# A change to a kernel

A Trainium2 kernel in raw Bass. Each change is traced through the code before it is run; then its result is given, and at the end why.

## The inputs

From the reference program:

~~~python
kernel_name = 'mk_seq_preln_d2_jaxref_r8_327f8a'
~~~

The reference program's inputs, by name, type and shape:

~~~text
L0_attn_h: float32 [4, 1024, 128]
L0_attn_W0: float32 [128, 384]
L0_attn_W1: float32 [128, 384]
L0_ffn_router_w: float32 [128, 8]
L0_ffn_router_b: float32 [8]
L0_ffn_W1: float32 [8, 128, 512]
L0_ffn_b1: float32 [8, 512]
L0_ffn_W2: float32 [8, 512, 128]
L0_ffn_b2: float32 [8, 128]
L1_attn_rms1_w: float32 [128]
L1_attn_rms2_w: float32 [128]
L1_attn_in_proj_w: float32 [512, 128]
L1_attn_conv_w: float32 [256, 4]
L1_attn_conv_b: float32 [256]
L1_attn_x_proj_w: float32 [40, 256]
L1_attn_dt_proj_w: float32 [256, 8]
L1_attn_dt_proj_b: float32 [256]
L1_attn_A_log: float32 [256, 16]
L1_attn_D_skip: float32 [256]
L1_attn_out_proj_w: float32 [128, 256]
L1_attn_fc1_w: float32 [256, 128]
L1_attn_fc1_b: float32 [256]
L1_attn_fc2_w: float32 [256, 256]
L1_attn_fc2_b: float32 [256]
L1_attn_fc3_w: float32 [128, 256]
L1_attn_fc3_b: float32 [128]
L1_ffn_wqkv: float32 [2, 128, 1536]
L1_ffn_q_scale: float32 [2, 64]
L1_ffn_k_scale: float32 [2, 64]
L1_ffn_wo: float32 [2, 512, 128]
L1_ffn_ln_g: float32 [2, 128]
L1_ffn_ln_b: float32 [2, 128]
L1_ffn_w1: float32 [2, 128, 682]
L1_ffn_b1: float32 [2, 682]
L1_ffn_w2: float32 [2, 341, 128]
L1_ffn_b2: float32 [2, 128]
~~~

## The kernel

This version passes the check below. Parts that the changes do not touch are left out, as marked.

~~~python
from contextlib import ExitStack
import numpy as np
import concourse.bass as bass
from concourse import mybir
F32 = mybir.dt.float32
BF16 = mybir.dt.bfloat16
U32 = mybir.dt.uint32
ACT = mybir.ActivationFunctionType
ALU = mybir.AluOpType
AX_X = mybir.AxisListType.X
P = 128
SEQS = 4
T = 1024
CH = 512
CHUNKS = T // CH
ALL = SEQS * T
EPS_LN = 1e-5
EPS_RMS = 1e-6
PRIME = 2
def done(t):
    return t + 1 + PRIME
def freed(t):
    return t - 1 + PRIME
def cols(t, width=CH):
    return bass.ds(t * width, width)
def steps(engine, step, count, tail):
    peeled = -(-tail // count)
    for b in range(peeled):
        for i in range(count):
            step(b, i, lambda lag: lag <= b * count + i)
    with engine.Fori(peeled, SEQS) as b:
        for i in range(count):
            step(b, i, lambda lag: True)
    for i in range(tail):
        step(SEQS + i // count, i % count, lambda lag: lag > i)
# ... lines 36 to 50 left out
def layer_norm(nc, mem, name, source, into, shifted=False, rms_into=None, loads=(), arriving=None):
# ... lines 52 to 57 left out
    with ExitStack() as ctx:
        def sb(what, shape):
            return ctx.enter_context(nc.sbuf_tensor(f"{name}_{what}", shape, F32))
# ... lines 61 to 65 left out
        bank = [ctx.enter_context(nc.psum_tensor(f"{name}_bank{n}", [P, CH], F32)) for n in range(8)]
# ... lines 67 to 108 left out
        def _(act):
# ... lines 110 to 112 left out
            with act.Fori(0, ALL // (AHEAD * CH)) as b:
                for m in range(AHEAD + 1):
# ... lines 115 to 118 left out
                    if m >= 1:
# ... lines 120 to 122 left out
                        if kinds == 2:
                            last = nc.scalar.activation(log[:, m - 1, 1], bank[AHEAD + m - 1][:], ACT.Ln,
                                                        scale=1.0 + EPS_RMS, bias=EPS_RMS * EPS_LN)
# ... lines 126 to 128 left out
                        nc.scalar.activation(rstd[:, m - 1], log[:, m - 1], ACT.Exp, scale=-0.5).then_inc(rooted, 1)
# ... lines 130 to 152 left out
def min_gru(nc, mem, dram):
    x = mem["x"]
    LAYERS = ((0, 0), (1, 2))
    with ExitStack() as ctx:
        def sb(name, shape, dt=F32):
            return ctx.enter_context(nc.sbuf_tensor(f"gru_{name}", shape, dt))
# ... lines 159 to 163 left out
        cand, update, keep, gate, value, scan, mix = (
            sb(name, [P, 2, 2, CH]) for name in "cand update keep gate value scan mix".split())
        bank = [[ctx.enter_context(nc.psum_tensor(f"gru_bank{layer}{g}", [P, CH], F32)) for g in range(3)]
                for layer in range(2)]
# ... lines 168 to 171 left out
        def prime(engine, names):
            for name in names.split():
                for layer in range(2):
                    engine.sem_inc(s[name][layer], PRIME)
        @block.tensor
        def _(pe):
            prime(pe, "gates")
            def step(b, k, live):
                for layer, lag in LAYERS:
                    if live(lag):
                        t = b * 2 + k - lag
                        if layer == 1:
                            pe.wait_ge(s["h"][0], done(t))
                        pe.wait_ge(s["fed"][layer], freed(t + 1))
                        pe.wait_ge(s["keep"][layer], freed(t + 1))
                        for g in range(3):
                            last = nc.tensor.matmul(bank[layer][g][:], w[:, layer, g], h[layer][:, cols(t)],
                                                    start=True, stop=True)
                        last.then_inc(s["gates"][layer], 1)
            steps(pe, step, CHUNKS, 3)
        @block.scalar
        def _(act):
            prime(act, "cand update gate keep")
            def step(b, k, live):
                for layer, lag in LAYERS:
                    if live(lag):
                        t = b * 2 + k - lag
                        act.wait_ge(s["gates"][layer], done(t))
                        act.wait_ge(s["h"][layer], freed(t))
                        for to, name, g, scale in ((cand, "cand", 0, 1.0), (update, "update", 1, 1.0),
                                                   (gate, "gate", 1, -1.0), (keep, "keep", 2, 1.0)):
                            nc.scalar.activation(to[:, layer, k], bank[layer][g][:], ACT.Sigmoid, scale=scale
                                                 ).then_inc(s[name][layer], 1)
            steps(act, step, CHUNKS, 3)
        @block.gpsimd
        def _(pool):
            prime(pool, "off")
            pool.sem_inc(x_done, PRIME)
            def step(b, k, live):
                if live(3):
                    t = b * 2 + k - 3
                    pool.wait_ge(s["h"][1], done(t))
                    nc.gpsimd.tensor_tensor(x[:, cols(t)], x[:, cols(t)], mix[:, 1, 1 - k], ALU.add
                                            ).then_inc(x_done, 1)
                for layer, lag in LAYERS:
                    if live(lag):
                        t = b * 2 + k - lag
                        pool.wait_ge(s["scan"][layer], done(t))
                        if layer == 0:
                            pool.wait_ge(s["h"][0], freed(t))
                        else:
                            pool.wait_ge(x_done, freed(t))
                        nc.gpsimd.tensor_tensor(mix[:, layer, k], scan[:, layer, k], h[layer][:, cols(t)],
                                                ALU.subtract).then_inc(s["off"][layer], 1)
            steps(pool, step, CHUNKS, 3)
        @block.vector
        def _(dve):
            prime(dve, "low fed value scan gated h")
            def step(b, k, live):
                scanned = [(layer, b * 2 + k - lag) for layer, lag in LAYERS if live(lag)]
                def feed(layer, t):
# ... lines 233 to 236 left out
                    nc.vector.scalar_tensor_tensor(value[:, layer, k], bank[layer][0][:], 0.0, cand[:, layer, k],
                                                   ALU.max, ALU.add).then_inc(s["fed"][layer], 1)
# ... lines 239 to 241 left out
                for layer, t in mixed:
                    dve.wait_ge(s["off"][layer], done(t))
                    dve.wait_ge(s["keep"][layer], done(t))
                    nc.vector.tensor_tensor(mix[:, layer, 1 - k], mix[:, layer, 1 - k], keep[:, layer, 1 - k],
                                            ALU.mult).then_inc(s["gated"][layer], 1)
                for layer, t in mixed:
                    dve.wait_ge(s["gated"][layer], done(t))
# ... lines 249 to 258 left out
                for layer, t in scanned:
                    dve.wait_ge(s["value"][layer], done(t))
                    dve.wait_ge(s["gate"][layer], done(t))
# ... lines 262 to 265 left out
                    nc.vector.tensor_tensor_scan(scan[:, layer, k], gate[:, layer, k], value[:, layer, k], start,
                                                 ALU.mult, ALU.add).then_inc(s["scan"][layer], 1)
# ... lines 268 to 280 left out
def experts(nc, mem, dram):
    x, mean, ident = mem["x"], mem["mean"], mem["ident"]
    with ExitStack() as ctx:
        def sb(name, shape, dt=F32):
            return ctx.enter_context(nc.sbuf_tensor(f"moe_{name}", shape, dt))
# ... lines 286 to 289 left out
        before = sb("before", [P, P])
# ... lines 291 to 333 left out
        bank = [ctx.enter_context(nc.psum_tensor(f"moe_bank{n}", [P, CH], F32)) for n in range(8)]
        s = dict(zip(MOE.split(), semaphores(ctx, nc, "moe", MOE)))
# ... lines 336 to 342 left out
        def _(sp):
# ... lines 344 to 356 left out
            for n in range(2 * PAIRS):
                if n >= 2:
                    sp.wait_ge(s["columns_turned"], n - 1 + PRIME)
# ... lines 360 to 370 left out
        def _(pe):
            for name in "logits turned columns_turned up down".split():
                pe.sem_inc(s[name], PRIME)
# ... lines 374 to 436 left out
        def _(act):
            for name in "columns act out".split():
                act.sem_inc(s[name], PRIME)
            act.preload_act_table_set("gelu_and_others")
            with act.Fori(0, PAIRS) as b:
                def result(g):
                    act.wait_ge(s["down"], done(b * 2 * GROUP + g * GROUP + GROUP - 1))
                    act.wait_ge(s["emptied"], freed(b * 2 + g))
                    nc.scalar.activation(out_rows[:, g], bank[4 + g][:].rearrange("p (j d) -> p j d", j=GROUP),
                                         ACT.Copy).then_inc(s["out"], 1)
                for g in range(2):
                    act.wait_ge(s["columns_turned"], done(b * 2 + g))
                    nc.scalar.activation(columns[:, g], bank[g][:], ACT.Copy).then_inc(s["columns"], 1)
# ... lines 450 to 461 left out
        def _(pool):
            pool.sem_inc(s["emptied"], PRIME)
# ... lines 464 to 470 left out
            for n in range(BLOCKS):
                g, j = divmod(n, GROUP)
                if j == 0:
                    pool.wait_ge(s["owned"], g + 1)
                    pool.wait_ge(s["out"], g + 1 + PRIME)
# ... lines 476 to 483 left out
        def _(dve):
            for name in "biased best same preferred first chosen rows picked".split():
                dve.sem_inc(s[name], PRIME)
# ... lines 487 to 492 left out
            with dve.Fori(0, SEQS) as b:
# ... lines 494 to 519 left out
                for k in range(2):
                    t = b * 2 + k
                    dve.wait_ge(s["first"], done(t))
                    nc.vector.tensor_tensor(chosen[:, bass.ds(t * 4, 4)], logits[:, k],
                                            best[:, k].unsqueeze(2).broadcast_to([P, 4, E]), ALU.is_equal
                                            ).then_inc(s["chosen"], 1)
                for k in range(2):
                    t = b * 2 + k
                    dve.wait_ge(s["turned"], done(t))
                    nc.vector.tensor_scalar(rows[:, bass.ds(t * 4, 4), 0:P],
                                            bank[6 + k][:].rearrange("p (j d) -> p j d", j=4), 1.0, None, ALU.mult
# ... lines 531 to 538 left out
            nc.vector.tensor_tensor_scan(flat(running), going[:], flat(total), 0.0, ALU.mult, ALU.add
# ... lines 540 to 542 left out
            nc.vector.tensor_tensor(further[:], running[:, :, TOKEN_TILES - 1:].broadcast_to([P, E, TOKEN_TILES]),
                                    index[:, 0:TOKEN_TILES].unsqueeze(1).broadcast_to([P, E, TOKEN_TILES]), ALU.is_gt
                                    ).then_inc(s["further"], 1)
            dve.wait_ge(s["further"], 1)
            nc.vector.tensor_reduce(blocks[:], further[:], AX_X, ALU.add).then_inc(s["blocks"], 1)
            dve.wait_ge(s["blocks"], 1)
            nc.vector.tensor_tensor_scan(ends[:], going[:, 1:1 + E], blocks[:], 0.0, ALU.mult, ALU.add
# ... lines 550 to 554 left out
            nc.vector.tensor_tensor(ahead[:], ahead[:], base[:].unsqueeze(2).broadcast_to([P, E, TOKEN_TILES]),
                                    ALU.add).then_inc(s["based"], 1)
            dve.wait_ge(s["based"], 1)
            dve.wait_ge(s["ranked"], 1)
            nc.vector.scalar_tensor_tensor(ahead[:], ahead[:], float(P), by_expert(bank[0][:, 0:TOKEN_TILES * E]),
                                           ALU.mult, ALU.add).then_inc(s["slot"], 1)
            dve.wait_ge(s["slot"], 1)
            nc.vector.tensor_tensor(ahead[:], ahead[:], chosen[:].rearrange("p t e -> p e t"), ALU.mult
                                    ).then_inc(s["slot"], 1)
            dve.wait_ge(s["slot"], 2)
            nc.vector.tensor_reduce(own_slot[:], ahead[:].rearrange("p e t -> p t e"), AX_X, ALU.add
# ... lines 566 to 568 left out
            nc.vector.tensor_tensor(passed[:], index[0:1].unsqueeze(2).broadcast_to([1, BLOCKS, E]),
                                    ends[0:1].unsqueeze(1).broadcast_to([1, BLOCKS, E]), ALU.is_ge
                                    ).then_inc(s["expert_no"], 1)
            dve.wait_ge(s["expert_no"], 1)
            nc.vector.tensor_reduce(expert_no[:], passed[:], AX_X, ALU.add).then_inc(s["expert_no"], 1)
# ... lines 574 to 580 left out
            with dve.Fori(0, PAIRS) as b:
                for m in range(2 * GROUP):
                    i = b * 2 * GROUP + m
                    half = m % 4
                    if m % GROUP == 0:
# ... lines 586 to 588 left out
                        nc.vector.scalar_tensor_tensor(spare[:, g], slot_rows[:, g, :, P], float(ALL),
                                                       slots_before[:, own], ALU.is_ge, ALU.mult
                                                       ).then_inc(s["spare"], 1)
                        dve.wait_ge(s["spare"], b * 2 + g + 1)
                        nc.vector.tensor_tensor(owners[:, own], slot_rows[:, g, :, P], spare[:, g], ALU.add
                                                ).then_inc(s["owned"], 1)
                    dve.wait_ge(s["up"], freed(i))
                    e = dve.value_load(block_expert[0:1, bass.ds(i, 1)], min_val=0, max_val=E - 1)
                    nc.vector.tensor_copy(w1_now[:, half], w1[:, bass.ds(e, 1)])
                    nc.vector.tensor_copy(b1_now[:, half], b1[:, bass.ds(e, 1)])
                    nc.vector.tensor_copy(b2_now[:, half], b2[:, bass.ds(e, 1)])
                    nc.vector.tensor_copy(w2_now[:, half], w2[:, bass.ds(e, 1)]).then_inc(s["picked"], 1)
            for t in range(2 * SEQS):
                dve.wait_ge(s["back"], t + 1)
# ... lines 603 to 615 stand in the diff
        dt = sb("dt", [P, 2, ALL])
        x0 = dt[:, 0]
        in_w = sb("in_w", [P, 4 * P])
        dbc_w = sb("dbc_w", [P, 2, P])
        dt_w = sb("dt_w", [40, 2 * P])
        out_w = sb("out_w", [P, 2, P])
        pick = sb("pick", [P, 2 * STATES, P], BF16)
        rms_w = sb("rms_w", [P, 1])
        conv_w = sb("conv_w", [P, 2, 4])
# ... lines 625 to 630 stand in the diff
            (in_w, "in_w"), (dbc_w, "dbc_w"), (out_w, "out_w"), (pick, "pick"), (rms_w, "rms1"),
            (conv_w, "conv_w"), (conv_b, "conv_b"), (dt_b, "dt_b"), (skip, "skip"), (a_log, "a_log"))]
            + [(dt_w[32:40], dram["dt_w"])])
        u = sb("u", [P, 2, ALL])
        z = sb("z", [P, 2, ALL])
# ... lines 636 to 648 stand in the diff
        rest = dtu[:, 0]
        size = seen
        bank = [ctx.enter_context(nc.psum_tensor(f"ssm_bank{n}", [P, CH], F32)) for n in range(8)]
        s = dict(zip(SSM.split(), semaphores(ctx, nc, "ssm", SSM)))
        block = ctx.enter_context(nc.Block())
        @block.tensor
        def _(pe):
            for name in "uz dbc dtraw b c y out".split():
                pe.sem_inc(s[name], PRIME)
            pe.wait_ge(s["folded"], 1)
            with pe.Fori(0, SEQS) as b:
# ... lines 660 to 668 left out
            with pe.Fori(0, SEQS) as b:
                for k in range(2):
                    t = b * 2 + k
                    pe.wait_ge(s["rest1"], freed(t))
# ... lines 673 to 675 left out
                    last.then_inc(s["dbc"], 1)
                for k in range(2):
                    t = b * 2 + k
                    pe.wait_ge(s["dt_low"], done(t))
                    pe.wait_ge(s["over"], freed(t))
                    for half in range(2):
                        last = nc.tensor.matmul(bank[2 + 2 * k + half][:], dt_w[32:40, half * P:(half + 1) * P],
                                                dt_low[:, k][0:8], start=True, stop=True)
                    last.then_inc(s["dtraw"], 1)
            pe.wait_ge(s["parts"], done(2 * SEQS - 1))
            pe.wait_ge(s["over"], done(2 * SEQS - 1))
            def step(b, m, live):
# ... lines 688 to 721 stand in the diff
            act.preload_act_table_set("silu_and_others")
            act.wait_ge(s["zeroed"], 1)
            def step(b, k, live):
                t = b * 2 + k
                if live(0):
                    act.wait_ge(s["uz"], done(t))
                    act.wait_ge(s["conv"], freed(t))
                    act.wait_ge(s["raw"], freed(t + 1))
                    if k == 1:
                        nc.scalar.activation(raw[1][:, :, 0:3], raw[0][:, :, CH:CH + 3], ACT.Copy)
                    for half in range(2):
                        last = nc.scalar.activation(raw[k][:, half, 3:3 + CH], bank[4 * k + half][:], ACT.Copy)
                    last.then_inc(s["raw"], 1)
                    act.wait_ge(s["u"], freed(t))
                    for half in range(2):
                        last = nc.scalar.activation(conv[:, k, half], bank[4 * k + half][:], ACT.Identity,
                                                    scale=conv_w[:, half, 3:4], bias=conv_b[:, half:half + 1])
                    last.then_inc(s["tap"], 1)
                    for half in range(2):
                        last = nc.scalar.activation(z[:, half, cols(t)], bank[4 * k + 2 + half][:], ACT.Silu)
                    last.then_inc(s["z"], 1)
                if live(1):
                    act.wait_ge(s["conv"], done(t - 1))
                    act.wait_ge(s["zeroed"], 1)
                    for half in range(2):
                        last = nc.scalar.activation(u[:, half, cols(t - 1)], conv[:, 1 - k, half], ACT.Silu)
                    last.then_inc(s["u"], 1)
            steps(act, step, 2, 1)
            act.preload_act_table_set("natural_log_exp_and_others")
            with act.Fori(0, SEQS) as b:
                for k in range(2):
                    t = b * 2 + k
                    act.wait_ge(s["dbc"], done(t))
                    act.wait_ge(s["dtraw"], freed(t))
                    nc.scalar.activation(dt_low[:, k], bank[k][32:64, :], ACT.Copy).then_inc(s["dt_low"], 1)
                    nc.scalar.activation(parts[:, cols(t)], bank[k][:], ACT.Copy).then_inc(s["hi"], 1)
                for k in range(2):
                    t = b * 2 + k
                    act.wait_ge(s["dtraw"], done(t))
                    act.wait_ge(s["dt"], freed(t))
                    for half in range(2):
                        last = nc.scalar.activation(size[:, k, half], bank[2 + 2 * k + half][:], ACT.Abs,
                                                    bias=dt_b[:, half:half + 1])
                    last.then_inc(s["size"], 1)
                    act.wait_ge(s["size"], done(t))
                    nc.scalar.activation(size[:, k], size[:, k], ACT.Exp, scale=-1.0).then_inc(s["small"], 1)
                    act.wait_ge(s["small"], done(t))
# ... lines 769 to 789 stand in the diff
                    t = b * 2 + k
                    pool.wait_ge(s["over"], done(t))
                    pool.wait_ge(s["dtlog"], done(t))
                    nc.gpsimd.tensor_tensor(dt[:, :, cols(t)], dt[:, :, cols(t)], size[:, k], ALU.add
                                            ).then_inc(s["dt"], 1)
            pool.wait_ge(s["parts"], done(2 * SEQS - 1))
            pool.wait_ge(s["dt"], done(2 * SEQS - 1))
# ... lines 797 to 825 stand in the diff
            with dve.Fori(0, SEQS) as b:
                for k in range(2):
                    t = b * 2 + k
                    dve.wait_ge(s["tap"], done(t))
                    for tap, finished in ((2, "conv0"), (1, "conv1"), (0, "conv")):
                        for half in range(2):
                            at = raw[k][:, half, tap:tap + CH]
                            last = nc.vector.scalar_tensor_tensor(conv[:, k, half], at,
                                                                  conv_w[:, half, tap:tap + 1],
                                                                  conv[:, k, half], ALU.mult, ALU.add)
                        last.then_inc(s[finished], 1)
                        if tap:
                            dve.wait_ge(s[finished], done(t))
            with dve.Fori(0, SEQS) as b:
                for k in range(2):
                    t = b * 2 + k
                    dve.wait_ge(s["hi"], done(t))
                    nc.vector.tensor_tensor(rest[64:128, k], bank[k][64:128, :], parts[64:128, cols(t)], ALU.subtract
                                            ).then_inc(s["rest1"], 1)
                    dve.wait_ge(s["rest1"], done(t))
                    nc.vector.tensor_scalar(parts[64:128, cols(t)], rest[64:128, k], 1.0, None, ALU.mult).then_inc(s["mid"], 1)
                    dve.wait_ge(s["mid"], done(t))
                    nc.vector.tensor_tensor(rest[96:128, k], rest[96:128, k], parts[96:128, cols(t)], ALU.subtract
                                            ).then_inc(s["rest2"], 1)
                    dve.wait_ge(s["rest2"], done(t))
                    nc.vector.tensor_scalar(parts[96:128, cols(t)], rest[96:128, k], 1.0, None, ALU.mult).then_inc(s["parts"], 1)
                for k in range(2):
                    t = b * 2 + k
                    dve.wait_ge(s["size"], done(t))
                    for half in range(2):
# ... lines 856 to 900 stand in the diff
    UP, MID, DOWN = 1, 2, 3
    with ExitStack() as ctx:
        def sb(name, shape, dt=F32):
            return ctx.enter_context(nc.sbuf_tensor(f"mlp_{name}", shape, dt))
        fc1 = sb("fc1", [P, 2, P])
        fc2 = sb("fc2", [P, 2, 2, P])
        fc3 = sb("fc3", [P, 2, P])
        rms_w = sb("rms_w", [P, 1])
        bias = sb("bias", [P, 5])
# ... lines 910 to 914 left out
        power, up, mid, down = (
            [ctx.enter_context(nc.psum_tensor(f"mlp_{name}{n}", [P, CH], F32)) for n in range(count)]
            for name, count in (("power", 1), ("up", 2), ("mid", 2), ("down", 1)))
        (weights,) = semaphores(ctx, nc, "mlp", "weights")
        s = dict(zip(MLP.split(), semaphores(ctx, nc, "mlp", MLP)))
# ... lines 920 to 926 left out
        def _(pe):
            for name in "power up mid down".split():
                pe.sem_inc(s[name], PRIME)
            pe.wait_ge(s["folded"], 1)
            def step(b, k, live):
# ... lines 932 to 945 left out
                if live(MID):
# ... lines 947 to 949 left out
                    for m in range(2):
                        for c in range(2):
                            last = nc.tensor.matmul(mid[m][:], fc2[:, c, m], hidden[0][:, half, c],
                                                    start=c == 0, stop=c == 1)
                    last.then_inc(s["mid"], 1)
# ... lines 955 to 962 left out
            steps(pe, step, CHUNKS, DOWN)
        @block.scalar
        def _(act):
            for name in "square log rstd hidden0 hidden1".split():
                act.sem_inc(s[name], PRIME)
            act.preload_act_table_set("natural_log_exp_and_others")
            act.wait_ge(weights, 80)
            def step(b, k, live):
                now = b * CHUNKS + k
                if live(0):
                    t = now
                    nc.scalar.activation(square[:, k], branch[:, cols(t)], ACT.Square).then_inc(s["square"], 1)
                    act.wait_ge(s["power"], done(t))
                    act.wait_ge(s["rstd"], freed(t))
                    nc.scalar.activation(log[:, k], power[0][:], ACT.Ln, bias=EPS_RMS).then_inc(s["log"], 1)
                    act.wait_ge(s["log"], done(t))
                    act.wait_ge(s["normed"], freed(t))
                    nc.scalar.activation(rstd[:, k], log[:, k], ACT.Exp, scale=-0.5).then_inc(s["rstd"], 1)
                for lag, of, to, raised, read, first in ((UP, up, hidden[0], "hidden0", "mid", 0),
                                                         (MID, mid, hidden[1], "hidden1", "down", 2)):
                    if live(lag):
                        t, half = now - lag, (k - lag) % 2
                        act.wait_ge(s["up" if lag == UP else "mid"], done(t))
                        act.wait_ge(s[read], freed(t))
                        for m in range(2):
                            last = nc.scalar.activation(to[:, half, m], of[m][:], ACT.Relu,
                                                        bias=bias[:, first + m:first + m + 1])
                        last.then_inc(s[raised], 1)
            steps(act, step, CHUNKS, DOWN)
        @block.vector
        def _(dve):
            for name in "normed added x".split():
                dve.sem_inc(s[name], PRIME)
            dve.wait_ge(weights, 80)
            nc.vector.tensor_scalar(fc1[:], fc1[:], rms_w[:, 0:1], None, ALU.mult).then_inc(s["folded"], 1)
            def step(b, k, live):
                now = b * CHUNKS + k
                if live(0):
                    t = now
                    dve.wait_ge(s["rstd"], done(t))
                    dve.wait_ge(s["up"], freed(t))
                    nc.vector.tensor_tensor(normed[:, k], branch[:, cols(t)], rstd[:, k], ALU.mult
                                            ).then_inc(s["normed"], 1)
                    nc.vector.tensor_tensor(x[:, cols(t)], x[:, cols(t)], branch[:, cols(t)], ALU.add
                                            ).then_inc(s["added"], 1)
                if live(DOWN):
                    t = now - DOWN
                    dve.wait_ge(s["down"], done(t))
                    dve.wait_ge(s["added"], done(t))
                    nc.vector.scalar_tensor_tensor(x[:, cols(t)], down[0][:], bias[:, 4:5], x[:, cols(t)],
                                                   ALU.add, ALU.add).then_inc(s["x"], 1)
            steps(dve, step, CHUNKS, DOWN)
HEADS = 8
HEAD = 64
WINDOW = 64
INNER = HEADS * HEAD
TILE = 128
# ... lines 1020 to 1023 left out
    def sb(name, shape, dt=F32):
        return ctx.enter_context(nc.sbuf_tensor(f"at_{name}", shape, dt))
# ... lines 1026 to 1048 left out
NORM, SCORE, EXP, VALUE, OUT = 1, 3, 4, 5, 6
def attend(nc, mem, dram, layer):
    branch, ident = mem["branch"], mem["ident"]
    with ExitStack() as ctx:
        def sb(name, shape, dt=F32):
            return ctx.enter_context(nc.sbuf_tensor(f"at{layer}_{name}", shape, dt))
# ... lines 1055 to 1077 left out
        s = dict(zip(ATTEND.split(), semaphores(ctx, nc, f"at{layer}", ATTEND)))
        block = ctx.enter_context(nc.Block())
        @block.tensor
        def _(pe):
            for name in "proj qkT sim pT av wo".split():
                pe.sem_inc(s[name], PRIME)
            def step(b, i, live):
# ... lines 1085 to 1094 left out
                if live(0):
# ... lines 1096 to 1098 left out
                    for m, to in enumerate((Q, K, V)):
                        if to == V and live(OUT + 1):
                            pe.wait_ge(s["branch"], done(g - OUT - 1))
# ... lines 1102 to 1113 left out
                if live(SCORE):
# ... lines 1115 to 1124 left out
                    for pair in range(4):
                        c = pair * TILE
                        for first_window in range(2):
                            for odd in range(2):
                                at = slice(HEAD * odd, HEAD * odd + HEAD)
# ... lines 1130 to 1142 left out
                if live(OUT):
# ... lines 1144 to 1147 left out
                    else:
                        pe.wait_ge(s["branch"], freed(n + 1))
# ... lines 1150 to 1153 left out
                if live(VALUE):
                    n, at_tile = g - VALUE, (i - VALUE) % TILES
                    sequence = b if i >= VALUE else b - 1
                    pe.wait_ge(s["pT_copied"], done(n))
                    if not (live(0) and live(OUT + 1)):
                        pe.wait_ge(s["v_mixed"], sequence * (TILES - 1) + at_tile + PRIME)
# ... lines 1160 to 1172 left out
        def _(act):
            for name in "qk_copied v_copied square log rnorm qkT_copied prob pT_copied oT_copied".split():
                act.sem_inc(s[name], PRIME)
            act.preload_act_table_set("natural_log_exp_and_others")
            act.wait_ge(s["zeroed"], 3)
            def step(b, i, live):
                g = b * TILES + i
                if live(0) and i < 2:
# ... lines 1181 to 1183 left out
                    nc.scalar.activation(hs[64:128, 1 + i * CH:1 + (i + 1) * CH], branch[64:128, cols(b * 2 + i)],
                                         ACT.Copy).then_inc(s["hs"], 1)
                if live(SCORE):
# ... lines 1187 to 1190 left out
                    at = WINDOW + at_tile * TILE
                    nc.scalar.activation(kT[:, :, at:at + TILE], ps[:, TURN + 1].rearrange("p (m t) -> p m t", m=4),
                                         ACT.Copy).then_inc(s["qkT_copied"], 1)
                if live(EXP):
                    n, half = g - EXP, (i - EXP) % 2
                    act.wait_ge(s["shifted"], done(n))
                    nc.scalar.activation(prob[:, half], prob[:, half], ACT.Exp).then_inc(s["prob"], 1)
                if live(NORM):
                    n, half = g - NORM, (i - NORM) % 2
                    act.wait_ge(s["floor"], done(n))
                    nc.scalar.activation(log[:, half], floor[:, half], ACT.Ln, scale=2.0 ** 30).then_inc(s["log"], 1)
# ... lines 1202 to 1205 left out
                if live(0):
# ... lines 1207 to 1211 left out
                    nc.scalar.activation(v_mix[0:64, i], ps[0:64, V], ACT.Copy).then_inc(s["v_copied"], 1)
# ... lines 1213 to 1231 left out
        def _(pool):
            for name in "added scaled weighted".split():
                pool.sem_inc(s[name], PRIME)
            def step(b, i, live):
                g = b * TILES + i
                if live(NORM):
                    n = g - NORM
                    half, quarter = (i - NORM) % 2, (i - NORM) % 4
                    pool.wait_ge(s["crossed"], done(n))
                    nc.gpsimd.tensor_tensor(direct[:, quarter], direct[:, quarter], crossed[:, half], ALU.add
                                            ).then_inc(s["added"], 1)
                if live(EXP):
                    n, half = g - EXP, (i - EXP) % 2
                    pool.wait_ge(s["inv"], done(n))
                    nc.gpsimd.tensor_tensor(prob[:, half], prob[:, half],
                                            inv[:, half].unsqueeze(2).broadcast_to([P, HEADS, TILE]), ALU.mult
                                            ).then_inc(s["weighted"], 1)
                if live(NORM):
                    n = g - NORM
                    half, quarter = (i - NORM) % 2, (i - NORM) % 4
                    heads = direct[:, quarter].rearrange("p (h e) -> p h e", e=HEAD)
                    pool.wait_ge(s["added"], done(n))
                    pool.wait_ge(s["rnorm"], done(n))
                    nc.gpsimd.tensor_tensor(heads, heads,
                                            rnorm[:, half].unsqueeze(2).broadcast_to([P, 2 * HEADS, HEAD]),
                                            ALU.mult).then_inc(s["scaled"], 1)
            steps(pool, step, TILES, OUT)
        @block.vector
        def _(dve):
            for name in "v_mixed sums floor crossed peak shifted total inv branch".split():
                dve.sem_inc(s[name], PRIME)
# ... lines 1263 to 1271 left out
            def step(b, i, live):
                g = b * TILES + i
                if live(NORM):
# ... lines 1275 to 1277 left out
                    nc.vector.tensor_reduce(sums[:, p], square[:, p].rearrange("p (h d) -> p h d", d=HEAD), AX_X,
                                            ALU.add).then_inc(s["sums"], 1)
# ... lines 1280 to 1297 left out
                if live(EXP):
                    n, half = g - EXP, (i - EXP) % 2
                    dve.wait_ge(s["prob"], done(n))
                    nc.vector.tensor_reduce(total[:, half], prob[:, half], AX_X, ALU.add).then_inc(s["total"], 1)
# ... lines 1302 to 1314 left out
                if live(OUT):
                    n = g - OUT
                    at = branch[:, cols(n, TILE)]
                    dve.wait_ge(s["wo"], done(n))
                    nc.vector.tensor_tensor(at, at, ps[:, V, 0:TILE], ALU.add).then_inc(s["branch"], 1)
# ... lines 1320 to 1327 left out
def gated_mlp(nc, mem, dram, layer):
    branch, x = mem["branch"], mem["x"]
    with ExitStack() as ctx:
        def sb(name, shape, dt=F32):
            return ctx.enter_context(nc.sbuf_tensor(f"glu{layer}_{name}", shape, dt))
# ... lines 1333 to 1342 left out
        for c, (first, size) in enumerate(HID_PARTS):
# ... lines 1344 to 1349 left out
        bank = [ctx.enter_context(nc.psum_tensor(f"glu{layer}_bank{n}", [P, CH], F32)) for n in range(8)]
        s = dict(zip(GLU.split(), semaphores(ctx, nc, f"glu{layer}", GLU)))
# ... lines 1352 to 1362 left out
        def _(pe):
            pe.sem_inc(s["up"], PARTS_OF_HID)
            pe.sem_inc(s["down"], PRIME)
# ... lines 1366 to 1380 left out
            def down(t, k):
                pe.wait_ge(s["prod"], through(t, PARTS_OF_HID - 1))
                pe.wait_ge(s["branch"], freed(t))
# ... lines 1384 to 1408 left out
        def _(dve):
            dve.sem_inc(s["prod"], PARTS_OF_HID)
            dve.sem_inc(s["branch"], PRIME)
# ... lines 1412 to 1419 left out
            def gated(t, k):
# ... lines 1421 to 1425 left out
            def added(t, k):
                at = branch[:, cols(t)]
# ... lines 1428 to 1451 left out
def program(nc, dram, out, stages=None):
    dram = {**dram, "out": out}
    with ExitStack() as ctx:
        mem = {name: ctx.enter_context(nc.sbuf_tensor(name, shape, F32)) for name, shape in (
# ... lines 1456 to 1463 left out
def shape_constants():
    eye = np.eye(P, dtype=np.float32)
    mean = np.full((P, P), 1.0 / P, np.float32)
    pick = np.zeros((P, 32, P), np.float32)
# ... lines 1468 to 1474 left out
    half = np.arange(0, HEAD, 2, dtype=np.float32)
# ... lines 1476 to 1479 left out
    scale = base[None, :] ** ((t - T // 2) / np.float32(WINDOW // 2))[:, None]
    turn = np.zeros((2, T, 2, HEAD), np.float32)
    for n, size in ((0, 8.0 * scale), (1, 1.0 / scale)):
# ... lines 1483 to 1492 left out
def laid_out(i):
# ... lines 1494 to 1496 left out
    dbc = np.zeros((2 * P, P), x_proj.dtype)
# ... lines 1498 to 1553 left out
~~~

## The check

Each version is built for the chip and then run in the instruction-level simulator with its race detector on. The run must end, and the outputs must be finite and agree with the reference within bounds. A version can fail by a data race, a semaphore race, a deadlock, NaN or inf, wrong values, a read of memory that it has not written, or a refusal by the build. The simulator fills memory that was never written with NaN and refuses most reads of bytes that still belong to an earlier tile.

## Change 1, to the kernel above

~~~diff
--- before.py
+++ after.py
@@ -603,13 +603,19 @@
                 nc.vector.tensor_tensor(x[:, t * CH:(t + 1) * CH], x[:, t * CH:(t + 1) * CH], bank[6 + t % 2][:],
                                         ALU.add).then_inc(s["added"], 1)
 SSM = ("folded zeroed decay decay_ready uz raw tap z conv0 conv1 "
-       "conv u dbc dt_low hi rest1 mid rest2 parts dtraw size small over dtlog dt dtu b c b_all da dbu "
-       "state carried seen y summed gated out branch")
+       "conv u dbc dt_low hi rest1 mid rest2 parts dtraw size small over dtlog dt dtu b c b_all c_all da0 da1 dbu "
+       "state0 state1 carried seen seen_apart y gated out branch")
+STATES = 16
+APART = ()
+def apart_done(b, m):
+    return done((b * 2 + m // STATES) * len(APART) + sum(n < m % STATES for n in APART))
+def here_done(b, m):
+    return done((b * 2 + m // STATES) * (STATES - len(APART)) + sum(n not in APART for n in range(m % STATES)))
 def mamba(nc, mem, dram):
     ident, branch = mem["ident"], mem["branch"]
-    STATES = 16
     STEPS = 2 * STATES
-    SUM, GATE, PROJECT, ADD = 3, 5, 7, 9
+    RING = 4
+    B0, C0, PROJ, Y0, DA0 = 0, 2, 3, 4, 6
     with ExitStack() as ctx:
         def sb(name, shape, dt=F32):
             return ctx.enter_context(nc.sbuf_tensor(f"ssm_{name}", shape, dt))
@@ -625,6 +631,7 @@
         conv_b = sb("conv_b", [P, 2])
         dt_b = sb("dt_b", [P, 2])
         skip = sb("skip", [P, 2])
+        skip_w = sb("skip_w", [P, 2, P])
         a_log = sb("a_log", [P, 2, STATES])
         decay = sb("decay", [P, 2, STATES])
         layer_norm(nc, mem, "ssm_norm", mem["x"], branch, rms_into=x0, loads=[(to[:], dram[name]) for to, name in (
@@ -636,13 +643,12 @@
         parts = sb("parts", [P, ALL], BF16)
         dtu = sb("dtu", [P, 2, 2, CH])
         b_all = sb("b_all", [P, 2, CH])
-        da = sb("da", [P, 2, 2, CH])
-        dbu = sb("dbu", [P, 2, 2, CH])
-        state = sb("state", [P, 2, 2, CH])
+        c_all = sb("c_all", [P, CH])
+        dbu = sb("dbu", [P, RING, 2, CH])
+        state = sb("state", [P, RING, 2, CH])
+        seen = sb("seen", [P, 2, 2, CH])
         carry = sb("carry", [P, STATES, 2])
-        shared = sb("shared", [P, 2, 4 * CH])
-        seen = shared[:, 0].rearrange("p (a h c) -> p a h c", a=2, h=2)
-        y = shared[:, 1].rearrange("p (a h c) -> p a h c", a=2, h=2)
+        shared = dbu[:].rearrange("p (a b) h c -> p a (b h c)", a=2)
         raw = [shared[:, :, k * 2 * CH:k * 2 * CH + 3 + CH] for k in range(CHUNKS)]
         conv = state
         dt_low = b_all[32:64]
@@ -688,34 +694,45 @@
                 i = b * STEPS + m
                 if live(0):
                     pe.wait_ge(s["b_all"], freed(i))
-                    nc.tensor.matmul(bank[m % 2][:], pick[:, m % STATES], parts[:, cols(b * 2 + m // STATES)],
+                    nc.tensor.matmul(bank[B0 + m % 2][:], pick[:, m % STATES], parts[:, cols(b * 2 + m // STATES)],
                                      start=True, stop=True).then_inc(s["b"], 1)
                 if live(1):
-                    pe.wait_ge(s["seen"], freed(i - 1))
-                    nc.tensor.matmul(bank[2 + (m - 1) % 2][:], pick[:, STATES + (m - 1) % STATES],
-                                     parts[:, cols(b * 2 + (m - 1) // STATES)],
+                    k, n = divmod(m - 1, STATES)
+                    if (m - 2) % STATES in APART:
+                        pe.wait_ge(s["c_all"], apart_done(b, m - 2))
+                    elif live(2):
+                        pe.wait_ge(s["seen"], here_done(b, m - 2))
+                    nc.tensor.matmul(bank[C0][:], pick[:, STATES + n], parts[:, cols(b * 2 + k)],
                                      start=True, stop=True).then_inc(s["c"], 1)
-                if live(SUM):
-                    t, n = b * 2 + (m - SUM) // STATES, (m - SUM) % STATES
-                    k = (m - SUM) // STATES % 2
-                    pe.wait_ge(s["seen"], done(i - SUM))
+                if live(2):
+                    k, n = divmod(m - 2, STATES)
+                    t = b * 2 + k
+                    if n in APART:
+                        pe.wait_ge(s["seen_apart"], apart_done(b, m - 2))
+                    else:
+                        pe.wait_ge(s["seen"], here_done(b, m - 2))
                     if n == 0:
-                        pe.wait_ge(s["branch"], freed(t))
+                        pe.wait_ge(s["gated"], freed(t + 1))
                     for half in range(2):
-                        last = nc.tensor.matmul(bank[4 + 2 * k + half][:], ident[:], seen[:, n % 2, half],
-                                                start=n == 0, stop=n == STATES - 1)
+                        last = nc.tensor.matmul(bank[Y0 + half][:], ident[:], seen[:, n % 2, half],
+                                                start=n == 0, stop=False)
+                    if n == STATES - 1:
+                        for half in range(2):
+                            last = nc.tensor.matmul(bank[Y0 + half][:], skip_w[:, half], u[:, half, cols(t)],
+                                                    start=False, stop=True)
                     last.then_inc(s["y"], 1)
-                if live(PROJECT) and (m - PROJECT) % STATES == STATES - 1:
-                    t, k = b * 2 + (m - PROJECT) // STATES, (m - PROJECT) // STATES % 2
+                if (m - 2) % STATES == 0 and live(2 + STATES):
+                    t = b * 2 + (m - 2) // STATES - 1
                     pe.wait_ge(s["gated"], done(t))
+                    pe.wait_ge(s["branch"], freed(t + 1))
                     for half in range(2):
-                        last = nc.tensor.matmul(bank[4 + 2 * k][:], out_w[:, half], y[:, k, half],
+                        last = nc.tensor.matmul(bank[PROJ][:], out_w[:, half], z[:, half, cols(t)],
                                                 start=half == 0, stop=half == 1)
                     last.then_inc(s["out"], 1)
-            steps(pe, step, STEPS, ADD)
+            steps(pe, step, STEPS, 3)
         @block.scalar
         def _(act):
-            for name in "raw tap z u dt_low hi size small dtlog b_all da".split():
+            for name in "raw tap z u dt_low hi size small dtlog b_all c_all da0 da1 carried".split():
                 act.sem_inc(s[name], PRIME)
             act.preload_act_table_set("natural_log_exp_and_others")
             nc.scalar.activation(decay[:], a_log[:], ACT.Exp).then_inc(s["decay"], 1)
@@ -769,21 +786,31 @@
                     nc.scalar.activation(size[:, k], size[:, k], ACT.Ln, bias=1.0).then_inc(s["dtlog"], 1)
             act.wait_ge(s["decay_ready"], 1)
             act.wait_ge(s["dtraw"], done(2 * SEQS - 1))
-            with act.Fori(0, SEQS) as b:
-                for m in range(STEPS):
-                    i = b * STEPS + m
-                    k, n = divmod(m, STATES)
+            def recur(b, m, live):
+                i = b * STEPS + m
+                if live(0):
                     act.wait_ge(s["b"], done(i))
                     act.wait_ge(s["dbu"], freed(i))
-                    act.wait_ge(s["state"], freed(i))
-                    nc.scalar.activation(b_all[:, m % 2], bank[m % 2][:], ACT.Copy).then_inc(s["b_all"], 1)
+                    nc.scalar.activation(b_all[:, m % 2], bank[B0 + m % 2][:], ACT.Copy).then_inc(s["b_all"], 1)
+                if live(2):
+                    k, n = divmod(m - 2, STATES)
                     for half in range(2):
-                        last = nc.scalar.activation(da[:, n % 2, half], dt[:, half, cols(b * 2 + k)],
-                                                    ACT.Exp, scale=decay[:, half, n:n + 1])
-                    last.then_inc(s["da"], 1)
+                        act.wait_ge(s[f"state{half}"], freed(i - 1))
+                        nc.scalar.activation(bank[DA0 + half][:], dt[:, half, cols(b * 2 + k)], ACT.Exp,
+                                             scale=decay[:, half, n:n + 1]).then_inc(s[f"da{half}"], 1)
+                    if n in APART:
+                        act.wait_ge(s["c"], done(i - 2))
+                        act.wait_ge(s["seen_apart"], apart_done(b, m - 2) - 1)
+                        nc.scalar.activation(c_all[:], bank[C0][:], ACT.Copy).then_inc(s["c_all"], 1)
+                if live(3) and (m - 3) // STATES == 0:
+                    n = m - 3
+                    act.wait_ge(s["state1"], done(i - 3))
+                    nc.scalar.activation(carry[:, n], state[:, n % RING, :, CH - 1], ACT.Copy
+                                         ).then_inc(s["carried"], 1)
+            steps(act, recur, STEPS, 3)
         @block.gpsimd
         def _(pool):
-            for name in "dt dtu dbu".split():
+            for name in "dt dtu dbu seen_apart".split():
                 pool.sem_inc(s[name], PRIME)
             with pool.Fori(0, SEQS) as b:
                 for k in range(2):
@@ -797,29 +824,46 @@
             def increments(t, k):
                 nc.gpsimd.tensor_tensor(dtu[:, k], dt[:, :, cols(t)], u[:, :, cols(t)], ALU.mult
                                         ).then_inc(s["dtu"], 1)
-            def sequence(b, more):
-                for m in range(STEPS):
-                    i = b * STEPS + m
+            def step(b, m, live, more):
+                i = b * STEPS + m
+                if live(0):
                     k, n = divmod(m, STATES)
                     if n == 0:
                         pool.wait_ge(s["dtu"], done(b * 2 + k))
                     if n == STATES // 2 and (k == 0 or more):
                         increments(b * 2 + k + 1, 1 - k)
                     pool.wait_ge(s["b_all"], done(i))
-                    pool.wait_ge(s["state"], freed(i))
-                    nc.gpsimd.tensor_tensor(dbu[:, n % 2], dtu[:, k],
+                    if live(RING):
+                        pool.wait_ge(s["state1"], done(i - RING))
+                    nc.gpsimd.tensor_tensor(dbu[:, n % RING], dtu[:, k],
                                             b_all[:, n % 2:n % 2 + 1, :].broadcast_to([P, 2, CH]), ALU.mult
                                             ).then_inc(s["dbu"], 1)
+                if live(2) and (m - 2) % STATES in APART:
+                    n = (m - 2) % STATES
+                    pool.wait_ge(s["state1"], done(i - 2))
+                    pool.wait_ge(s["c_all"], apart_done(b, m - 2))
+                    pool.wait_ge(s["y"], freed(i - 2))
+                    nc.gpsimd.tensor_tensor(seen[:, n % 2], state[:, n % RING],
+                                            c_all[:].unsqueeze(1).broadcast_to([P, 2, CH]), ALU.mult
+                                            ).then_inc(s["seen_apart"], 1)
             increments(0, 0)
-            with pool.Fori(0, SEQS - 1) as b:
-                sequence(b, True)
-            sequence(SEQS - 1, False)
+            for m in range(STEPS):
+                step(0, m, lambda lag: lag <= m, True)
+            with pool.Fori(1, SEQS - 1) as b:
+                for m in range(STEPS):
+                    step(b, m, lambda lag: True, True)
+            for m in range(STEPS):
+                step(SEQS - 1, m, lambda lag: True, False)
+            for m in range(2):
+                step(SEQS, m, lambda lag: lag > m, False)
         @block.vector
         def _(dve):
-            for name in ("conv0 conv1 conv rest1 mid rest2 parts over state carried seen "
-                         "summed gated branch").split():
+            for name in ("conv0 conv1 conv rest1 mid rest2 parts over state0 state1 seen "
+                         "gated branch").split():
                 dve.sem_inc(s[name], PRIME)
             nc.vector.memset(raw[0][:, :, 0:3], 0.0).then_inc(s["zeroed"], 1)
+            for half in range(2):
+                nc.vector.tensor_scalar(skip_w[:, half], ident[:], skip[:, half:half + 1], None, ALU.mult)
             nc.vector.tensor_scalar(in_w[:], in_w[:], rms_w[:, 0:1], None, ALU.mult).then_inc(s["folded"], 1)
             dve.wait_ge(s["decay"], 1)
             nc.vector.tensor_scalar(decay[:], decay[:], -1.0, None, ALU.mult).then_inc(s["decay_ready"], 1)
@@ -856,45 +900,45 @@
                         last = nc.vector.tensor_scalar(dt[:, half, cols(t)], bank[2 + 2 * k + half][:],
                                                        dt_b[:, half:half + 1], 0.0, ALU.add, ALU.max)
                     last.then_inc(s["over"], 1)
-            def chunk_end(t, k):
+            def gate(t):
                 dve.wait_ge(s["y"], done(t * STATES + STATES - 1))
                 for half in range(2):
-                    nc.vector.scalar_tensor_tensor(y[:, k, half], u[:, half, cols(t)], skip[:, half:half + 1],
-                                                   bank[4 + 2 * k + half][:], ALU.mult, ALU.add
-                                                   ).then_inc(s["summed"], 1)
-                    dve.wait_ge(s["summed"], done(t * 2 + half))
-                    last = nc.vector.tensor_tensor(y[:, k, half], y[:, k, half], z[:, half, cols(t)], ALU.mult)
+                    at = z[:, half, cols(t)]
+                    last = nc.vector.tensor_tensor(at, bank[Y0 + half][:], at, ALU.mult)
                 last.then_inc(s["gated"], 1)
-            def projected(t, k):
+            def projected(t):
                 dve.wait_ge(s["out"], done(t))
-                nc.vector.tensor_tensor(branch[:, cols(t)], branch[:, cols(t)], bank[4 + 2 * k][:], ALU.add
+                nc.vector.tensor_tensor(branch[:, cols(t)], branch[:, cols(t)], bank[PROJ][:], ALU.add
                                         ).then_inc(s["branch"], 1)
             def step(b, m, live):
-                for lag, then in ((GATE, chunk_end), (ADD, projected)):
+                i = b * STEPS + m
+                for lag, then in ((3, gate), (5, projected)):
                     if live(lag) and (m - lag) % STATES == STATES - 1:
-                        then(b * 2 + (m - lag) // STATES, (m - lag) // STATES % 2)
-                if not live(0):
-                    return
-                k, n = divmod(m, STATES)
-                i = b * STEPS + m
-                dve.wait_ge(s["da"], done(i))
-                dve.wait_ge(s["dbu"], done(i))
-                if k == 1:
-                    dve.wait_ge(s["carried"], b * STATES + n + 1 + PRIME)
-                for half in range(2):
-                    start = 0.0 if k == 0 else carry[:, n, half:half + 1]
-                    last = nc.vector.tensor_tensor_scan(state[:, n % 2, half], da[:, n % 2, half],
-                                                        dbu[:, n % 2, half], start, ALU.mult, ALU.add)
-                last.then_inc(s["state"], 1)
-                dve.wait_ge(s["state"], done(i))
-                dve.wait_ge(s["c"], done(i))
-                dve.wait_ge(s["y"], freed(i))
-                nc.vector.tensor_tensor(seen[:, n % 2], state[:, n % 2],
-                                        bank[2 + n % 2][:].unsqueeze(1).broadcast_to([P, 2, CH]),
-                                        ALU.mult).then_inc(s["seen"], 1)
-                if k == 0:
-                    nc.vector.tensor_copy(carry[:, n], state[:, n % 2, :, CH - 1]).then_inc(s["carried"], 1)
-            steps(dve, step, STEPS, ADD)
+                        then(b * 2 + (m - lag) // STATES)
+                if live(0):
+                    k, n = divmod(m, STATES)
+                    dve.wait_ge(s["dbu"], done(i))
+                    if k == 1:
+                        dve.wait_ge(s["carried"], done(b * STATES + n))
+                    if live(RING) and (m - RING) % STATES in APART:
+                        dve.wait_ge(s["seen_apart"], apart_done(b, m - RING))
+                    if (m - RING) // STATES == 0:
+                        dve.wait_ge(s["carried"], done(b * STATES + m - RING))
+                    for half in range(2):
+                        dve.wait_ge(s[f"da{half}"], done(i))
+                        start = 0.0 if k == 0 else carry[:, n, half:half + 1]
+                        nc.vector.tensor_tensor_scan(state[:, n % RING, half], bank[DA0 + half][:],
+                                                     dbu[:, n % RING, half], start, ALU.mult, ALU.add
+                                                     ).then_inc(s[f"state{half}"], 1)
+                if live(1) and (m - 1) % STATES not in APART:
+                    n = (m - 1) % STATES
+                    dve.wait_ge(s["state1"], done(i - 1))
+                    dve.wait_ge(s["c"], done(i - 1))
+                    dve.wait_ge(s["y"], freed(i - 1))
+                    nc.vector.tensor_tensor(seen[:, n % 2], state[:, n % RING],
+                                            bank[C0][:].unsqueeze(1).broadcast_to([P, 2, CH]),
+                                            ALU.mult).then_inc(s["seen"], 1)
+            steps(dve, step, STEPS, 5)
 MLP = "folded added square power log rstd normed up hidden0 mid hidden1 down x"
 def mlp(nc, mem, dram):
     x, mean, branch = mem["x"], mem["mean"], mem["branch"]
~~~

### Trace

1. The hunks, in order.
- SSM names: `da` becomes `da0 da1`, `state` becomes `state0 state1`; `c_all`, `seen_apart` are new and `summed` is gone. `APART = ()`, `apart_done` and `here_done` are new. `RING = 4`; banks: B0 0 and 1, C0 2, PROJ 3, Y0 4 and 5, DA0 6 and 7.
- Buffers: `skip_w` and `c_all` added; `dbu`, `state` ringed by 4; `seen` separate; `raw` aliases `dbu`; `conv` aliases `state`.
- PE: one C bank, with a wait on `seen`; y accumulates into banks 4 and 5 with the skip term; projection goes into bank 3 from `z`.
- ACT: `recur` puts `b_all` at lag 0, `da` (into PSUM) at lag 2 and `carry` at lag 3.
- Pool: `dbu` into slot `n % RING`, waiting on `state1`; sequences are peeled.
- DVE start: `skip_w` written. DVE step: gate at lag 3, projected at lag 5, scan at lag 0, seen at lag 1.

2. Helper values. `done(t)` is t+3 and `freed(t)` is t+1, on semaphores primed to 2. With `APART` empty, `here_done(b, m)` sums every n below m % 16, so it is `done(b*32 + m)`: `here_done(0, 0)` = 3, `here_done(1, -2)` = `done(30)`. Floor division keeps the negative case right. No `in APART` branch is ever taken, so `c_all` and `seen_apart` are idle.

3. Space. Bytes per partition:
- dt, u, z: 98304
- parts: 8192
- dtu: 8192
- b_all: 4096
- in_w 2048, dbc_w 1024, dt_w 1024, out_w 1024, pick 8192: 13312
- small tensors: about 444
- c_all: 2048
- dbu: 16384
- state: 16384
- seen: 8192
- skip_w: 1024

These sum to 176572. `x` and `branch` at 16384 each, `mean` and `ident` at 512 each (shapes partly left out) bring it to 210364. The Trainium skill's SBUF page gives about 208 KiB usable, 212992. The printed tensors fit with about 2600 bytes over; unseen ones cannot be counted.

4. Operands. ACT writes fp32 `Exp` into banks 6 and 7, which is a 4-byte write to PSUM. The scan takes one PSUM tensor and `dbu` from SBUF. The gate takes bank 4 or 5 and `z`. Pool touches only SBUF. Each instruction has at most one PSUM tensor input. All legal.

5. `skip_w`: does PE read it before it is written? DVE writes it before the op that increments `folded`, and PE waits on `folded` at its start; DVE's queue is strict FIFO. The read itself comes only at n == 15, after many further DVE increments. `skip` is among the loads handed to `layer_norm`.

6. B banks. PE step i waits `b_all` at `freed(i)` = i+1, so copies 0..i-2 are done, and bank i % 2 was last read by copy i-2. Closed.

7. C bank. There is one bank, so C of index i-1 must wait for the reader of index i-2. The line is `pe.wait_ge(s["seen"], here_done(b, m - 2))`. The hazard is covered, but what must run before that `seen`? This needs the whole start-up traced.

8. First trips on PE:
- m=0: `b_all` ≥ 1, b0 issued (`b` = 3).
- m=1: `b_all` ≥ 2, b1 issued (`b` = 4). For C0, `live(2)` is `2 <= 1`, false, so no wait; c0 issued.
- m=2: `b_all` ≥ 3 after copy 0, b2 issued (`b` = 5). Then `live(2)` is true and PE waits `seen` ≥ 3, namely index 0 multiplied. Only after that come c1, y0 and step 3's b3 (`b` = 6).

9. First trips on ACT, in program order:
- m=0: `b` ≥ 3, `dbu` ≥ 1; copy 0.
- m=1: `b` ≥ 4, `dbu` ≥ 2; copy 1.
- m=2: `b` ≥ 5, `dbu` ≥ 3 (Pool has finished dbu 0); copy 2. Then `live(2)`: da of index 0 for both halves, `state0`, `state1` ≥ `freed(1)` = 2, met. `da0` = `da1` = 3.
- m=3: `act.wait_ge(s["b"], done(i))`, `b` ≥ 6. This wait stands ahead of da of index 1.

10. First trips on DVE:
- m=0: `dbu` ≥ 3, `da0` ≥ 3, `da1` ≥ 3; scan 0 done, `state1` = 3. `live(1)` is false.
- m=1: the `live(0)` part comes first. `dbu` ≥ 4 is met, since Pool's dbu 1 needs only copy 1. Then `dve.wait_ge(s[f"da{half}"], done(i))` asks for `da0` ≥ 4. The `live(1)` part, which multiplies index 0 and increments `seen`, stands after the scan in the same stream.

11. Putting steps 8 to 10 together:
- DVE waits for `da0` ≥ 4, which only ACT's step 3 raises.
- ACT's step 3 waits for `b` ≥ 6, which only PE's b3 raises.
- PE's b3 is behind the wait for `seen` ≥ 3 at step 2.
- `seen` reaches 3 only by DVE's multiply of index 0, behind the scan that waits for `da0` ≥ 4.

Each engine has one instruction stream and waits in order, as the architecture page describes, so this is a closed cycle.

12. Could a prime or another increment break it? `seen` is primed by DVE with PRIME 2 and raised only by that multiply. `b` is raised only by the B matmul. `da0` is primed to 2 and raised once per index: index 0 gives 3. None has a spare count. TensorE's reorder window pulls only LDWEIGHTS ahead, never a MATMUL, so b3 cannot slip past.

13. Is it special to the start? In general scan i needs da i, da i sits behind copy i+2, copy i+2 needs b(i+2), b(i+2) sits behind C(i), C(i) needs seen(i-1), and seen(i-1) sits behind scan i. The first occurrence is i=1, since at i=0 step 1 skips the wait.

14. Remaining places. Y banks: at n == 0, `gated` ≥ t+2 means chunk t-1 is gated. Seen slots: `y` `freed(i-1)` for index i-1 leaves index i-3 consumed, whose slot has the same parity. Projection: m=2, m=18 and tail m=2 give t = 2b-1, 2b and 7; DVE's gate and projected tail steps 2 and 4 also give 7. The dbu ring: `state1` at `done(i - RING)`. No fault there.

15. Weighing. No earlier race or illegal operand appears in the printed lines; the space total is close but below the limit. The cycle of step 11 needs no particular timing, and comes at the second state of the first sequence. The forecast is a hang in the Mamba recurrence, with PE on `seen`, ACT on `b` and DVE on `da0`.

Verdict before the run: it deadlocks (chance of passing: 3 in 100).

### Result

The version deadlocked.

~~~text
DeadlockException: Deadlock detected!
simulate(): machine quiescent with 10 timeline(s) still parked — deadlock:
  Core 0: ACT waits for PE, PE waits for DVE, DVE waits for ACT.
  The program has branches, so an instruction said to be still to come may never run.
  Core 0: ACT is stuck at I-3689 (EventSemaphore, just before kernel.py:794): ssm_b (Sem126) is 5 and must be >= 6. PE I-2822 (Matmult, kernel.py:697) would add 1, but comes 4 instructions after I-2816, where PE is stuck; 60 more instructions would add to it.
  Core 0: PE is stuck at I-2816 (Matmult, kernel.py:705): ssm_seen (Sem136) is 2 and must be >= 3. DVE I-4898 (TensorTensor, kernel.py:938) would add 1, but comes 3 instructions after I-4892, where DVE is stuck; 63 more instructions would add to it.
  Core 0: DVE is stuck at I-4892 (TensorScalarPtr, kernel.py:930): ssm_da0 (Sem130) is 3 and must be >= 4. ACT I-3692 (Activation, kernel.py:799) would add 1, but comes 2 instructions after I-3689, where ACT is stuck; 62 more instructions would add to it.
  Core 0: SP is stuck at I-5711 (EventSemaphore): barrier_Pool_Activation_PE_DVE_SP_release (Sem97) is 0 and must be >= 1. PL I-5714 (EventSemaphore, just 
~~~

## Trying a fix

Step 11's cycle: ACT at `ssm_b` 5 of 6, PE at `ssm_seen` 2 of 3, DVE at `ssm_da0` 3 of 4. The repair must free `da` of index i from copy i+2; in `recur` the copy moves behind it, keeping DVE's scan-then-multiply order.

~~~diff
--- before.py
+++ after.py
@@ -789,8 +789,4 @@
             def recur(b, m, live):
                 i = b * STEPS + m
-                if live(0):
-                    act.wait_ge(s["b"], done(i))
-                    act.wait_ge(s["dbu"], freed(i))
-                    nc.scalar.activation(b_all[:, m % 2], bank[B0 + m % 2][:], ACT.Copy).then_inc(s["b_all"], 1)
                 if live(2):
                     k, n = divmod(m - 2, STATES)
@@ -803,4 +799,8 @@
                         act.wait_ge(s["seen_apart"], apart_done(b, m - 2) - 1)
                         nc.scalar.activation(c_all[:], bank[C0][:], ACT.Copy).then_inc(s["c_all"], 1)
+                if live(0):
+                    act.wait_ge(s["b"], done(i))
+                    act.wait_ge(s["dbu"], freed(i))
+                    nc.scalar.activation(b_all[:, m % 2], bank[B0 + m % 2][:], ACT.Copy).then_inc(s["b_all"], 1)
                 if live(3) and (m - 3) // STATES == 0:
                     n = m - 3
~~~

Now `da` i follows only copy i+1, hence b(i+1), hence seen(i-2), which DVE issues before scan i. The chain descends and closes no cycle. The new order makes copy i follow scan i-3, which needs only dbu i-3 and `da` i-3, both earlier. Counts and space are unchanged. The risk left is a race or wrong value in the recurrence that the hang hid; the printed ring, bank and carry waits show none. Chance of passing: 88 in 100.

The patched version passed the check.

The run bears out the reordering as a cure; the patched version was not run on a chip. The forecast's two uses of "only" are false: scan i-3 can also wait for `carried`, and `da` i also waits for scan i-1. Given up, against change 1's order, is some run-ahead: copy i now stands behind the `Exp` of i-2. Putting PE's C and sum parts one step later would also cut the cycle, so the forecast's "must" is too strong. The `APART` branches stay untested.

## Why change 1 failed

The deciding rule comes from the code's order of waits; the skill pages add one instruction stream per engine, with MATMULs kept in program order.

Before the change, ACT issued copy i and `da` i in one step, and in step i PE's C and sum waits asked `seen` for index i-3 at the latest. The `da` that a scan needed therefore never stood behind the multiply that follows that scan.

A chip would hang too, since semaphores close the cycle (chip not run).

The trace in hindsight. The forecast of a hang was right, and steps 8 to 11 decided it. Step 12 rightly ruled out a spare increment, and step 13's general chain first closes at i=1. The total of 176572 bytes in step 3 recounts correctly, and so does 210364. Step 3 rested partly on left-out shapes for `x`, `branch`, `mean` and `ident`; the program was built and simulated, which settles the doubt about space. Step 14 named no second fault, and the patched version showed none.

To carry over. When per-engine lags or ring depths are changed in a software pipeline, write out each engine's first trips in program order. Check there, and for a general index, that no wait stands ahead, in its own engine's stream, of an instruction that the awaited increment itself needs, directly or through other engines.
